# A change to a kernel

A Trainium2 kernel in Tile for eight cores. Each change is traced through the code before it is run; then its result is given, and at the end why.

## The inputs

From the reference program:

~~~python
kernel_name = 'mk_conv_preact_d2_conv_nchw96_a0aab5'
~~~

The reference program's inputs, by name, type and shape, before any split over the cores:

~~~text
x: bfloat16 [8, 96, 256, 256]
L0_conv_qkv_w: bfloat16 [288, 96, 1, 1]
L0_conv_qkv_dw_w: bfloat16 [288, 1, 3, 3]
L0_conv_proj_w: bfloat16 [96, 96, 1, 1]
L1_conv_w1: bfloat16 [24, 96]
L1_conv_gamma: bfloat16 [24]
L1_conv_beta: bfloat16 [24]
L1_conv_running_mean: bfloat16 [24]
L1_conv_running_var: bfloat16 [24]
L1_conv_w2: bfloat16 [864, 24]
L1_conv_b2: bfloat16 [864]
L1_conv_bias: bfloat16 [96]
~~~

## The kernel

This version passes the check below. Lines that stand in the diff are not repeated here, as marked.

~~~python
# ... lines 1 to 3 stand in the diff
from concourse import mybir
from concourse.libnrt import PhysicalAddress, get_dma_mask_from_physical, logical_to_physical_core_id
BF = mybir.dt.bfloat16
F32 = mybir.dt.float32
ALU = mybir.AluOpType
ACT = mybir.ActivationFunctionType
AX = mybir.AxisListType
B, C, H, W = 8, 96, 256, 256
NC = 8
RB = H // NC
PW = 262
XR = RB + 4
BR, BC = 8, 10
IR, IC = BR + 2, BC + 2
NI, NO = IR * IC, BR * BC
NRB, NJ = RB // BR, 26
NT = 2 * NJ
SZ = 240
def input_shard_spec():
    return {}
def kernel(tc, ins, outs):
    nc = tc.nc
# ... lines 26 to 31 stand in the diff
        for j in range(C):
            if i // 3 == j // 3:
                gmat_np[i, j] = 1.0 / (3 * NC)
    sel_np = np.zeros((C, 48), np.float32)
    for i in range(48):
        sel_np[48 + i, i] = 1.0
    hm_np = np.full((48, 48), -30000.0, np.float32)
    for i in range(48):
        for j in range(48):
            if i // 16 == j // 16:
                hm_np[i, j] = 0.0
    delta_np = np.zeros((24, 81), np.float32)
    for t in range(9):
        delta_np[:, t * 9 + t] = 1.0
    sbig_np = np.zeros((9, SZ), np.float32)
    for t in range(9):
        sbig_np[t, 96 + (t // 3) * IC + (t % 3)] = 1.0
    cm_np = np.ones((NO, 1), np.float32)
# ... lines 50 to 55 stand in the diff
    packed = np.zeros((128, 1024), np.float32)
# ... lines 57 to 69 stand in the diff
        tc.sbuf_pool(name="small", bufs=2) as sp,
        tc.psum_pool(name="pbig", bufs=3) as pb,
# ... lines 72 to 86 stand in the diff
            a = sp.tile(shape, F32, name="rq_a", tag=f"rqa{shape[1]}")
            y = sp.tile(shape, F32, name="rq_y", tag=f"rqy{shape[1]}")
            nc.vector.tensor_scalar(out=t[:], in0=v.bitcast(I32), scalar1=1, scalar2=None, op0=ALU.logical_shift_right)
            nc.vector.tensor_scalar(out=y[:].bitcast(I32), in0=t[:], scalar1=-1.0, scalar2=float(0x5F3759DF), op0=ALU.mult, op1=ALU.add)
            for i in range(3):
# ... lines 92 to 97 stand in the diff
        nc.sync.dma_start(out=hmask[:], in_=d_mask[bass.ds(pid, 1), :, :].rearrange("o p f -> (o p) f"))
        ys = [cp.tile([NI, C, NT], BF, name=f"y{i}") for i in range(2)]
        lflat = ys[0][:].rearrange("p c t -> p (c t)")
        lpos = [0]
        def lview(shape):
            n = int(np.prod(shape[1:]))
            v = lflat[: shape[0], lpos[0] : lpos[0] + n]
            lpos[0] += n + n % 2
            return v.rearrange("p (a b) -> p a b", a=shape[1]) if len(shape) == 3 else v
        def k(name, rows=None):
            p0, r, n = cols[name]
            return tb[: (rows or r), p0 : p0 + n]
        identb = cp.tile([128, 128], BF, name="identb")
        nc.vector.tensor_copy(out=identb[:], in_=k("ident"))
        sbig = cp.tile([9, SZ], BF, name="sbig")
        nc.vector.tensor_copy(out=sbig[:], in_=k("sbig"))
        wn = lview([C, 3, C])
        qw = ins["L0_conv_qkv_w"].rearrange("o i a b -> o (i a b)")
        dn = lview([C, 3, 9])
        dw = ins["L0_conv_qkv_dw_w"].rearrange("o i a b -> o (i a b)")
        for src, dst in ((qw, wn), (dw, dn)):
            for g in range(2):
                nc.sync.dma_start(out=dst[0:48, g, :], in_=src[48 * g : 48 * g + 48, :])
                nc.sync.dma_start(out=dst[48:96, g, :], in_=src[96 + 48 * g : 96 + 48 * g + 48, :])
            nc.sync.dma_start(out=dst[:, 2, :], in_=src[192:288, :])
        pn = lview([C, C])
        nc.sync.dma_start(out=pn[:], in_=ins["L0_conv_proj_w"].rearrange("o i a b -> o (i a b)"))
        w1n = lview([24, C])
        nc.sync.dma_start(out=w1n[:], in_=ins["L1_conv_w1"][:, :])
        w2n = lview([C, 9, 24])
        nc.sync.dma_start(out=w2n[:], in_=ins["L1_conv_w2"].rearrange("(c t) j -> c t j", t=9))
        b2n = lview([C, 9])
        nc.sync.dma_start(out=b2n[:], in_=ins["L1_conv_b2"].rearrange("(c t) -> c t", t=9))
        vecs = lview([24, 4])
        for i, n in enumerate(("gamma", "beta", "running_mean", "running_var")):
            nc.sync.dma_start(out=vecs[:, i : i + 1], in_=ins["L1_conv_" + n].rearrange("(p o) -> p o", o=1))
        biasb = lview([C, 1])
        nc.sync.dma_start(out=biasb[:], in_=ins["L1_conv_bias"].rearrange("(p o) -> p o", o=1))
        dvrow = lview([1, C * 9])
        nc.sync.dma_start(out=dvrow[:], in_=dw[192:288, :].flatten().rearrange("(o n) -> o n", o=1))
        bias = cp.tile([C, 1], F32, name="bias")
        nc.vector.tensor_copy(out=bias[:], in_=biasb[:])
        vf = cp.tile([24, 4], F32, name="vf")
        nc.vector.tensor_copy(out=vf[:], in_=vecs[:])
        bna = cp.tile([24, 1], F32, name="bna")
        bnc = cp.tile([24, 1], F32, name="bnc")
        nc.vector.tensor_scalar(out=bnc[:], in0=vf[:, 3:4], scalar1=1e-5, scalar2=None, op0=ALU.add)
        rsqrt(bna[:], bnc[:], [24, 1])
        nc.vector.tensor_tensor(out=bna[:], in0=bna[:], in1=vf[:, 0:1], op=ALU.mult)
        nc.vector.tensor_tensor(out=bnc[:], in0=bna[:], in1=vf[:, 2:3], op=ALU.mult)
        nc.vector.tensor_tensor(out=bnc[:], in0=vf[:, 1:2], in1=bnc[:], op=ALU.subtract)
        def pe_t(dst, src, kk, m):
            pt = ps.tile([128, 512], F32, name="pt", tag="s")
            nc.tensor.matmul(pt[:m, :kk], lhsT=src, rhs=identb[:kk, :kk], start=True, stop=True)
            nc.vector.tensor_copy(out=dst, in_=pt[:m, :kk])
        wT = cp.tile([C, 3, C], BF, name="wT")
        dwT = cp.tile([9, 3, C], BF, name="dwT")
        for g in range(3):
            pe_t(wT[:, g, :], wn[:, g, :], C, C)
            pe_t(dwT[:, g, :], dn[:, g, :], C, 9)
        projT = cp.tile([48, 2, C], BF, name="projT")
        for g in range(2):
# ... lines 160 to 166 stand in the diff
        pe_t(b2T[:], b2n[:], C, 9)
        ones1 = cp.tile([1, 128], BF, name="ones1")
        nc.vector.memset(ones1[:], 1.0)
        dwb = cp.tile([97, 9, C], BF, name="dwb")
        for i in range(2):
            pt = ps.tile([128, 512], F32, name="pt", tag="s")
            nc.tensor.matmul(pt[:97, :432], lhsT=ones1[:, :97], rhs=dvrow[:, 432 * i : 432 * i + 432], start=True, stop=True)
            nc.vector.tensor_copy(out=dwb[:, :, 48 * i : 48 * i + 48].rearrange("p t v -> p v t"),
                                  in_=pt[:97, :432].rearrange("p (v t) -> p v t", t=9))
        def toeplitz(dst, rhs, nch):
            per = 512 // nch
            o = 0
            while o < NO:
                pt = pb.tile([128, 2, 512], F32, name="mm", tag="mm")
                n = min(2 * per, NO - o)
                for i in range(n):
                    r, cc = divmod(o + i, BC)
                    s = 96 - (r * IC + cc)
                    nc.tensor.matmul(pt[:NI, i // per, (i % per) * nch : (i % per + 1) * nch],
                                     lhsT=sbig[:, s : s + NI], rhs=rhs, start=True, stop=True)
                if n == 2 * per:
                    evac(dst[:, :, o : o + n].rearrange("p c (b i) -> p b i c", b=2),
                         pt[:NI, :, : per * nch].rearrange("p b (i c) -> p b i c", c=nch), n * nch)
                else:
                    for b0 in range(0, n, per):
                        m = min(per, n - b0)
                        evac(dst[:, :, o + b0 : o + b0 + m].rearrange("p c i -> p i c"),
                             pt[:NI, b0 // per, : m * nch].rearrange("p (i c) -> p i c", c=nch), m * nch)
                o += n
        T = cp.tile([NI, 3 * C * NO + 48], BF, name="T")
        nc.vector.memset(T[:, 3 * C * NO :], 0.0)
        for g in range(3):
            toeplitz(T[:, g * C * NO : (g + 1) * C * NO].rearrange("p (c o) -> p c o", o=NO), dwT[:, g, :], C)
# ... lines 200 to 224 stand in the diff
            a = cp.tile([48, C], BF, name=f"attn{g}")
            nc.vector.memset(a[:], 0.0)
            Ag.append(a)
        mcol = [cp.tile([C, 97], F32, name=f"mcol{i}") for i in range(2)]
        for m in mcol:
            nc.vector.memset(m[:], 0.0)
        def allgather(dst, src, nm):
            with tc.collective(replica_groups=group, shared_outs=[dst], sems=1, stream=nm) as cc:
# ... lines 233 to 239 stand in the diff
            pt = ps.tile([128, 512], F32, name="pt", tag="s")
            nc.tensor.matmul(pt[:C, 0:2], lhsT=k("gmat"), rhs=s[:, 0:2], start=True, stop=True)
            nc.vector.tensor_copy(out=s[:, 2:4], in_=pt[:C, 0:2])
            nc.vector.tensor_tensor(out=s[:, 5:6], in0=s[:, 2:3], in1=s[:, 2:3], op=ALU.mult)
            nc.vector.tensor_tensor(out=s[:, 5:6], in0=s[:, 3:4], in1=s[:, 5:6], op=ALU.subtract)
# ... lines 245 to 255 stand in the diff
            nc.vector.tensor_copy(out=ms[:, 0:1], in_=mv[:, 0:1])
            nc.vector.tensor_tensor(out=ms[:, 1:2], in0=mv[:, 0:1], in1=mv[:, 0:1], op=ALU.mult)
            nc.vector.tensor_tensor(out=ms[:, 1:2], in0=ms[:, 1:2], in1=mv[:, 1:2], op=ALU.add)
# ... lines 259 to 276 stand in the diff
            wrf = sp.tile([C, 3, C], F32, name="wrf", bufs=1)
            nc.vector.tensor_scalar(out=wrf[:], in0=wT[:], scalar1=s[:, 4:5], scalar2=None, op0=ALU.mult)
            mc = mcol[0]
            nc.vector.tensor_scalar(out=mc[:, 96:97], in0=s[:, 2:3], scalar1=-1.0, scalar2=None, op0=ALU.mult)
            pt = ps.tile([128, 512], F32, name="pt", tag="s")
            nc.tensor.matmul(pt[:97, : 3 * C], lhsT=mc[:], rhs=wrf[:].rearrange("p g c -> p (g c)"), start=True, stop=True)
            wr = sp.tile([97, 3, C], BF, name="wr")
            nc.vector.tensor_copy(out=wr[0:C, :, :], in_=wrf[:])
            nc.vector.tensor_copy(out=wr[96:97, :, :], in_=pt[96:97, : 3 * C].rearrange("p (g c) -> p g c", g=3))
# ... lines 286 to 313 stand in the diff
            zv = z[:, : NT * C].rearrange("p (t c) -> p t c", c=C)
            for c0 in range(0, C, 16):
                pt = pb.tile([128, 2, 512], F32, name="mm", tag="mm")
                for i in range(16):
                    o = base + (c0 + i) * NO
                    nc.tensor.matmul(pt[:, i // 8, (i % 8) * NT : (i % 8 + 1) * NT], lhsT=Tt[:, o : o + 128],
                                     rhs=y[:, c0 + i, :], start=True, stop=True)
                evac(zv[:, :, c0 : c0 + 16].rearrange("p t (b i) -> p b i t", b=2),
                     pt[:NO, :, : 8 * NT].rearrange("p b (i t) -> p b i t", t=NT), 16 * NT)
            return z
        def from_blocks(z, h, put, rls=(0, 1)):
            for rl in rls:
                rb = 2 * h + rl
                for j0, n in ((0, 9), (9, 9), (18, 8)):
                    wd = n * BC
                    pt = pb.tile([128, 2, 1024], BF, name="mmt", tag="mm")
                    pv = pt[:, 0, : BR * wd].rearrange("p (r w) -> p r w", r=BR)
                    for i in range(n):
                        t = rl * NJ + j0 + i
# ... lines 333 to 381 stand in the diff
                nc.tensor.matmul(pt[:C, 0, :512], lhsT=d["wv"][:, t, :],
                                 rhs=xa[:, dy : dy + RB + 2 : RB + 1, dx : dx + W],
# ... lines 384 to 394 stand in the diff
            nc.vector.tensor_reduce(out=g2[:], in_=d["gal"][:].rearrange("p r f -> p f r"), axis=AX.X, op=ALU.add)
            sm = sp.tile([C, 16], F32, name="sm")
            nc.vector.tensor_scalar(out=sm[:, 8:10], in0=g2[:, 48:98:49], scalar1=1e-24, scalar2=None, op0=ALU.max)
            rsqrt(sm[:, 10:12], sm[:, 8:10], [C, 2])
            for g in range(2):
                ri = sm[:, 10 + g : 11 + g]
                gs = sp.tile([C, 48], F32, name="gsc", bufs=1)
                nc.vector.tensor_scalar(out=gs[:], in0=g2[:, 49 * g : 49 * g + 48], scalar1=ri, scalar2=None, op0=ALU.mult)
                pt = ps.tile([128, 512], F32, name="pt", tag="s")
                nc.tensor.matmul(pt[:48, :48], lhsT=gs[:], rhs=k("sel"), start=True, stop=True)
                r4 = sm[0:48, 4 * g + 1 : 4 * g + 2]
                nc.vector.tensor_scalar(out=r4, in0=ri[0:48], scalar1=0.25, scalar2=None, op0=ALU.mult)
                lg = sp.tile([48, 48], F32, name="lg", bufs=1)
                nc.vector.scalar_tensor_tensor(out=lg[:], in0=pt[:48, :48], scalar=r4, in1=k("hm"), op0=ALU.mult, op1=ALU.add)
                mx = sm[0:48, 4 * g + 2 : 4 * g + 3]
                nc.vector.tensor_reduce(out=mx, in_=lg[:], axis=AX.X, op=ALU.max, negate=True)
                su = sm[0:48, 4 * g + 3 : 4 * g + 4]
                nc.scalar.activation(out=lg[:], in_=lg[:], func=ACT.Exp, bias=mx, scale=1.0, accum_out=su)
                nc.vector.reciprocal(out=su, in_=su)
                nc.vector.tensor_scalar(out=Ag[g][:, 48 * g : 48 * g + 48], in0=lg[:], scalar1=su, scalar2=None, op0=ALU.mult)
            pt = ps.tile([128, 512], F32, name="pt", tag="s")
            for g in range(2):
# ... lines 417 to 496 stand in the diff
                    n = 0
                    for r in range(1, NC):
# ... lines 499 to 537 stand in the diff
~~~

## The check

Each version is built for the chip and then run in the instruction-level simulator with its race detector on. The run must end, and the outputs must be finite and agree with the reference within bounds. A version can fail by a data race, a semaphore race, a deadlock, NaN or inf, wrong values, a read of memory that it has not written, or a refusal by the build. The simulator fills memory that was never written with NaN and refuses most reads of bytes that still belong to an earlier tile. Tile gives a tile its slot at its first write; tiles of one tag take their slots in the order in which the code first writes them, while other ready work may be reordered; a deadlock over slots is found when the kernel is built.

## Change 1, to the kernel above

~~~diff
--- before.py
+++ after.py
@@ -1,3 +1,4 @@
+import ml_dtypes
 import numpy as np
 import concourse.bass as bass
 import concourse.tile as tile
@@ -26,6 +27,7 @@
     x, out = ins["x"], outs[0]
     group = [list(range(NC))]
     pid = nc.sync.partition_id()
+    pid_a = nc.scalar.partition_id()
     ident_np = np.eye(128, dtype=np.float32)
     gmat_np = np.zeros((C, C), np.float32)
     for i in range(C):
@@ -50,6 +52,9 @@
     for p in range(NO):
         if p % BC >= 6:
             cm_np[p, 0] = 0.0
+    ctr_np = np.zeros((9, C), np.float32)
+    ctr_np[4, :] = 1.0
+    ones9_np = np.ones((C, 9), np.float32)
     mask_np = np.ones((NC, 128, 2), np.float32)
     mask_np[0, :, 0] = 0.0
     mask_np[7, :, 1] = 0.0
@@ -57,13 +62,19 @@
     cols = {}
     pos = 0
     for name, arr in (("ident", ident_np), ("gmat", gmat_np), ("sel", sel_np), ("hm", hm_np),
-                      ("delta", delta_np), ("sbig", sbig_np), ("cm", cm_np)):
+                      ("delta", delta_np), ("sbig", sbig_np), ("cm", cm_np),
+                      ("ctr", ctr_np), ("ones9", ones9_np)):
         packed[: arr.shape[0], pos : pos + arr.shape[1]] = arr
         cols[name] = (pos, arr.shape[0], arr.shape[1])
         pos += arr.shape[1]
     packed = packed[:, :pos].copy()
     d_packed = nc.inline_tensor(packed, name="k_consts")
     d_mask = nc.inline_tensor(mask_np, name="k_masks")
+    rows_np = np.zeros((NC, XR, PW), np.float32)
+    rows_np[:, :, 1:257] = 1.0
+    rows_np[0, 0:2] = 0.0
+    rows_np[7, XR - 2 :] = 0.0
+    d_rows = nc.inline_tensor(rows_np.reshape(NC, XR * PW).astype(ml_dtypes.bfloat16), name="k_rows")
     stage = [nc.dram_tensor(f"k_stage{b}", [C, H * W], BF) for b in range(B)]
     with (
         tc.sbuf_pool(name="const", bufs=1) as cp,
@@ -72,15 +83,32 @@
         tc.psum_pool(name="psmall", bufs=1) as ps,
     ):
         load = {"v": 0.0, "a": 0.0}
-        def evac(o, i, n, only=None):
-            cv, ca = n / 0.96 + 75, n / 1.2 + 60
-            e = only or ("v" if load["v"] + cv <= load["a"] + ca else "a")
-            if e == "v":
+        bg = []
+        later = []
+        def tick():
+            if bg:
+                bg.pop(0)()
+        def drain_bg():
+            while bg:
+                bg.pop(0)()
+        def flush():
+            while later:
+                later.pop(0)()
+        def evac(o, i, n, add=None, half=False):
+            tick()
+            cv, ca = n / (1.92 if half else 0.96) + 70, n / 1.2 + 55
+            if load["v"] + cv <= load["a"] + ca:
                 load["v"] += cv
-                nc.vector.tensor_copy(out=o, in_=i)
+                if add is None:
+                    nc.vector.tensor_copy(out=o, in_=i)
+                else:
+                    nc.vector.tensor_scalar(out=o, in0=i, scalar1=add, scalar2=None, op0=ALU.add)
             else:
                 load["a"] += ca
-                nc.scalar.copy(out=o, in_=i)
+                if add is None:
+                    nc.scalar.copy(out=o, in_=i)
+                else:
+                    nc.scalar.activation(out=o, in_=i, func=ACT.Identity, bias=add, scale=1.0)
         I32 = mybir.dt.int32
         def rsqrt(dst, v, shape):
             t = sp.tile(shape, I32, name="rq_i", tag=f"rqi{shape[1]}")
@@ -92,6 +120,17 @@
                 nc.vector.tensor_tensor(out=a[:], in0=y[:], in1=y[:], op=ALU.mult)
                 nc.vector.scalar_tensor_tensor(out=a[:], in0=a[:], scalar=-0.5, in1=v, op0=ALU.mult, op1=ALU.mult)
                 nc.vector.scalar_tensor_tensor(out=dst if i == 2 else y[:], in0=a[:], scalar=1.5, in1=y[:], op0=ALU.add, op1=ALU.mult)
+        xas = [cp.tile([97, XR, PW], BF, name=f"xa{i}") for i in range(3)]
+        def x_load(b):
+            xa = xas[b % 3]
+            st[b]["xa"] = xa
+            nc.sync.dma_start(out=xa[0:C, 2 : 2 + RB, 1:257], in_=x[b, :, bass.ds(pid * RB, RB), :])
+            nc.sync.dma_start(out=xa[0:C, 0:2, 1:257], in_=x[b, :, bass.ds((pid * RB + (H - 2)) % H, 2), :])
+            nc.sync.dma_start(out=xa[0:C, XR - 2 : XR, 1:257], in_=x[b, :, bass.ds((pid * RB + RB) % H, 2), :])
+        st = [dict() for _ in range(B)]
+        for i in range(3):
+            nc.scalar.dma_start(out=xas[i][96:97, :, :].rearrange("p r w -> p (r w)"), in_=d_rows[bass.ds(pid_a, 1), :])
+        x_load(0)
         tb = cp.tile([128, pos], F32, name="tb")
         nc.sync.dma_start(out=tb[:], in_=d_packed[:, :])
         hmask = cp.tile([128, 2], F32, name="hmask")
@@ -160,7 +199,7 @@
             pe_t(projT[:, g, :], pn[:, 48 * g : 48 * g + 48], C, 48)
         w1T = cp.tile([C, 24], F32, name="w1T")
         pe_t(w1T[:], w1n[:], 24, C)
-        w2T = cp.tile([24, 9, C], F32, name="w2T")
+        w2T = cp.tile([24, 9, C], BF, name="w2T")
         for t in range(9):
             pe_t(w2T[:, t, :], w2n[:, t, :], C, 24)
         b2T = cp.tile([9, C], F32, name="b2T")
@@ -200,25 +239,15 @@
         T2 = cp.tile([NI, C * NO + 48], BF, name="T2")
         nc.vector.memset(T2[:, C * NO :], 0.0)
         zs = [cp.tile([NO, NT * C + 32], BF, name=f"z{i}") for i in range(2)]
-        xbs = [cp.tile([97, 13 * NI + 8], BF, name=f"xb{i}") for i in range(2)]
+        xbs = [cp.tile([97, NJ * NI + 8], BF, name=f"xb{i}") for i in range(2)]
         for z in zs:
             nc.vector.memset(z[:, NT * C :], 0.0)
         for xb in xbs:
-            nc.vector.memset(xb[:, 13 * NI :], 0.0)
+            nc.vector.memset(xb[:, NJ * NI :], 0.0)
         rot = {"y": 0, "z": 0, "xb": 0}
         def nxt(lst, key):
             rot[key] += 1
             return lst[rot[key] % len(lst)]
-        xas = []
-        for i in range(3):
-            xa = cp.tile([97, XR, PW], BF, name=f"xa{i}")
-            nc.vector.memset(xa[:, :, 0:1], 0.0)
-            nc.vector.memset(xa[:, :, 257:PW], 0.0)
-            nc.vector.memset(xa[96:97, :, 1:257], 1.0)
-            for r0, m in ((0, 0), (XR - 2, 1)):
-                nc.vector.tensor_scalar(out=xa[96:97, r0 : r0 + 2, 1:257], in0=xa[96:97, r0 : r0 + 2, 1:257],
-                                        scalar1=hmask[96:97, m : m + 1], scalar2=None, op0=ALU.mult)
-            xas.append(xa)
         vT = cp.tile([C, RB + 2, W], BF, name="vT")
         Ag = []
         for g in range(2):
@@ -233,7 +262,6 @@
                 (recv,) = cc.sems
                 inc = cc.remote_dma_broadcast_einops(dst, src, remote_sem=recv, repeat="R p f -> S p R f")
                 cc.wait_inc(recv, inc, acquire=[dst])
-        st = [dict() for _ in range(B)]
         def group_stats(all8, tag):
             s = sp.tile([C, 8], F32, name="gs" + tag)
             nc.vector.tensor_reduce(out=s[:, 0:2], in_=all8.rearrange("p r f -> p f r"), axis=AX.X, op=ALU.add)
@@ -245,11 +273,12 @@
             nc.vector.tensor_scalar(out=s[:, 5:6], in0=s[:, 5:6], scalar1=1e-5, scalar2=None, op0=ALU.add)
             rsqrt(s[:, 4:5], s[:, 5:6], [C, 1])
             return s
-        def band_stats(src, tag):
-            bs = sp.tile([C, 16, 6], F32, name="bs" + tag, bufs=1)
-            for i in range(16):
+        def stat_pieces(bs, src):
+            def piece(i):
                 nc.vector.bn_stats(out=bs[:, i, :], in_=src(i))
-            load["v"] += 16 * (512 / 0.96 + 70)
+                load["v"] += 512 / 0.96 + 70
+            return piece
+        def stat_end(bs, tag):
             mv = sp.tile([C, 2], F32, name="mv" + tag)
             ms = sp.tile([C, 2], F32, name="ms" + tag)
             nc.vector.bn_aggr(out=mv[:], in_=bs[:].rearrange("p a b -> p (a b)"))
@@ -259,18 +288,23 @@
             return ms
         def S1(b):
             d = st[b]
-            xa = xas[b % 3]
-            d["xa"] = xa
-            nc.sync.dma_start(out=xa[0:C, 2 : 2 + RB, 1:257], in_=x[b, :, bass.ds(pid * RB, RB), :])
-            nc.sync.dma_start(out=xa[0:C, 0:2, 1:257], in_=x[b, :, bass.ds((pid * RB + (H - 2)) % H, 2), :])
-            nc.sync.dma_start(out=xa[0:C, XR - 2 : XR, 1:257], in_=x[b, :, bass.ds((pid * RB + RB) % H, 2), :])
-            for r0, m in ((0, 0), (XR - 2, 1)):
-                nc.vector.tensor_scalar(out=xa[0:C, r0 : r0 + 2, 1:257], in0=xa[0:C, r0 : r0 + 2, 1:257],
-                                        scalar1=hmask[0:C, m : m + 1], scalar2=None, op0=ALU.mult)
-            ms = band_stats(lambda i: xa[0:C, 2 + 2 * i : 4 + 2 * i, 1:257], "x")
-            al = sp.tile([C, NC, 2], F32, name="alx")
-            allgather(al[:], ms[:], "ag1")
-            d["alx"] = al
+            xa = d["xa"]
+            bs = sp.tile([C, 16, 6], F32, name="bsx", bufs=1)
+            piece = stat_pieces(bs, lambda i: xa[0:C, 2 + 2 * i : 4 + 2 * i, 1:257])
+            def begin():
+                nc.vector.memset(xa[0:C, :, 0:1], 0.0)
+                nc.vector.memset(xa[0:C, :, 257:PW], 0.0)
+                for r0, m in ((0, 0), (XR - 2, 1)):
+                    nc.vector.tensor_scalar(out=xa[0:C, r0 : r0 + 2, 1:257], in0=xa[0:C, r0 : r0 + 2, 1:257],
+                                            scalar1=hmask[0:C, m : m + 1], scalar2=None, op0=ALU.mult)
+            def end():
+                ms = stat_end(bs, "x")
+                al = sp.tile([C, NC, 2], F32, name="alx")
+                d["alx"] = al
+                later.append(lambda: allgather(al[:], ms[:], "ag1"))
+            bg.append(begin)
+            bg.extend([lambda i=i: piece(i) for i in range(16)])
+            bg.append(end)
         def fold(b):
             d = st[b]
             s = group_stats(d["alx"][:], "x")
@@ -286,28 +320,51 @@
             wv = sp.tile([97, 9, C], BF, name="wv", bufs=1)
             nc.vector.tensor_tensor(out=wv[:], in0=dwb[:], in1=wr[:, 2:3, :].to_broadcast([97, 9, C]), op=ALU.mult)
             d["wr"], d["wv"] = wr, wv
-        def xblocks(xa, rb, j0):
+        def xblocks(xa, rb, sub=None):
             xb = nxt(xbs, "xb")
-            w = xa[:, 1 + BR * rb : 1 + BR * rb + IR, BC * j0 : BC * j0 + IC]
-            src = bass.AP(w.tensor, w.offset, [list(w.ap[0]), [BC, 13], [PW, IR], [1, IC]])
-            nc.gpsimd.tensor_copy(out=xb[:, : 13 * NI].rearrange("p (j r c) -> p j r c", r=IR, c=IC), in_=src)
+            p = 97 if sub is None else C
+            w = xa[0:p, 1 + BR * rb : 1 + BR * rb + IR, 0:IC]
+            src = bass.AP(w.tensor, w.offset, [list(w.ap[0]), [BC, NJ], [PW, IR], [1, IC]])
+            dst = xb[0:p, : NJ * NI].rearrange("p (j r c) -> p j r c", r=IR, c=IC)
+            if sub is None:
+                nc.gpsimd.tensor_copy(out=dst, in_=src)
+            else:
+                nc.gpsimd.tensor_scalar(out=dst, in0=src, scalar1=sub, scalar2=None, op0=ALU.subtract)
             return xb
-        def to_blocks(xa, h, rhs):
+        GR = ((0, 10), (10, 10), (20, 6))
+        def to_blocks(xa, h, rhss):
+            yl = [nxt(ys, "y") for _ in rhss]
+            for rl in range(2):
+                xb = xblocks(xa, 2 * h + rl)
+                for i0, n in GR:
+                    t = NJ * rl + i0
+                    for y, rhs in zip(yl, rhss):
+                        pt = pb.tile([128, 2, 512], F32, name="mm", tag="mm")
+                        for i in range(n):
+                            nc.tensor.matmul(pt[:, i // 5, (i % 5) * C : (i % 5 + 1) * C],
+                                             lhsT=xb[:, (i0 + i) * NI : (i0 + i) * NI + 128], rhs=rhs, start=True, stop=True)
+                        if n == 10:
+                            evac(y[:, :, t : t + 10].rearrange("p c (b i) -> p b i c", b=2),
+                                 pt[:NI, :, : 5 * C].rearrange("p b (i c) -> p b i c", c=C), n * C)
+                        else:
+                            evac(y[:, :, t : t + 6].rearrange("p c (b i) -> p b i c", b=2),
+                                 pt[:NI, :, : 3 * C].rearrange("p b (i c) -> p b i c", c=C), n * C)
+            flush()
+            return yl
+        def to_blocks_raw(xa, h, mean):
             y = nxt(ys, "y")
-            for ch in range(4):
-                xb = xblocks(xa, 2 * h + ch // 2, 13 * (ch % 2))
-                for i0, n in ((0, 10), (10, 3)):
-                    pt = pb.tile([128, 2, 512], F32, name="mm", tag="mm")
+            for rl in range(2):
+                xb = xblocks(xa, 2 * h + rl, mean)
+                for i0, n in ((0, 20), (20, 6)):
+                    t = NJ * rl + i0
+                    m = n // 2
+                    pt = pb.tile([128, 2, 1024], BF, name="mmt", tag="mm")
                     for i in range(n):
-                        nc.tensor.matmul(pt[:, i // 5, (i % 5) * C : (i % 5 + 1) * C],
-                                         lhsT=xb[:, (i0 + i) * NI : (i0 + i) * NI + 128], rhs=rhs, start=True, stop=True)
-                    t = 13 * ch + i0
-                    if n == 10:
-                        evac(y[:, :, t : t + 10].rearrange("p c (b i) -> p b i c", b=2),
-                             pt[:NI, :, : 5 * C].rearrange("p b (i c) -> p b i c", c=C), n * C)
-                    else:
-                        evac(y[:, :, t : t + n].rearrange("p c i -> p i c"),
-                             pt[:NI, 0, : n * C].rearrange("p (i c) -> p i c", c=C), n * C)
+                        nc.tensor.transpose(pt[:, i // m, (i % m) * C : (i % m + 1) * C],
+                                            xb[0:C, (i0 + i) * NI : (i0 + i) * NI + 128], identb[:C, :C])
+                    evac(y[:, :, t : t + n].rearrange("p c (b i) -> p b i c", b=2),
+                         pt[:NI, :, : m * C].rearrange("p b (i c) -> p b i c", c=C), n * C)
+            flush()
             return y
         def conv_blocks(y, Tt, base):
             z = nxt(zs, "z")
@@ -333,49 +390,50 @@
                         nc.tensor.transpose(pv[:, :, BC * i : BC * (i + 1)], z[:, t * C : t * C + 128], identb[:NO, :NO])
                     wv = min(wd, W - BC * j0)
                     put(rb, BC * j0, wv, pv[:C, :, :wv])
-        def S2qk(b):
+        def gram(gsb, g, h, z):
+            zv = z[:, : NT * C].rearrange("p (t c) -> p t c", c=C)
+            nc.vector.tensor_scalar(out=zv[:, NJ - 1 : NT : NJ, :], in0=zv[:, NJ - 1 : NT : NJ, :],
+                                    scalar1=k("cm"), scalar2=None, op0=ALU.mult)
+            pg = ps.tile([128, 512], F32, name="pg", tag="g")
+            for t in range(NT):
+                nc.tensor.matmul(pg[:, :C], lhsT=z[:, t * C : t * C + 128], rhs=z[:, t * C : t * C + C],
+                                 start=(t == 0), stop=(t == NT - 1))
+                if t % 16 == 15:
+                    tick()
+            o = gsb[:, g * C : (g + 1) * C]
+            if h == 0:
+                nc.vector.tensor_copy(out=o, in_=pg[:C, :C])
+            else:
+                nc.vector.tensor_tensor(out=o, in0=pg[:C, :C], in1=o, op=ALU.add)
+        def S2(b, hook):
             d = st[b]
             xa = d["xa"]
-            fold(b)
+            wr = d["wr"]
             gsb = sp.tile([C, 2 * C], F32, name="gsb", bufs=1)
-            def gram(g, h, z):
-                zv = z[:, : NT * C].rearrange("p (t c) -> p t c", c=C)
-                nc.vector.tensor_scalar(out=zv[:, NJ - 1 : NT : NJ, :], in0=zv[:, NJ - 1 : NT : NJ, :],
-                                        scalar1=k("cm"), scalar2=None, op0=ALU.mult)
-                pg = ps.tile([128, 512], F32, name="pg", tag="g")
-                for t in range(NT):
-                    nc.tensor.matmul(pg[:, :C], lhsT=z[:, t * C : t * C + 128], rhs=z[:, t * C : t * C + C],
-                                     start=(t == 0), stop=(t == NT - 1))
-                o = gsb[:, g * C : (g + 1) * C]
-                if h == 0:
-                    nc.vector.tensor_copy(out=o, in_=pg[:C, :C])
-                else:
-                    nc.vector.tensor_tensor(out=o, in0=pg[:C, :C], in1=o, op=ALU.add)
-            units = [(g, h) for h in range(2) for g in range(2)]
-            ya, za = {}, {}
-            for i in range(len(units) + 2):
-                if i < len(units):
-                    g, h = units[i]
-                    ya[i] = to_blocks(xa, h, d["wr"][:, g, :])
-                if 1 <= i <= len(units):
-                    g, h = units[i - 1]
-                    za[i - 1] = conv_blocks(ya[i - 1], T, g * C * NO)
-                if i >= 2:
-                    g, h = units[i - 2]
-                    gram(g, h, za[i - 2])
-            gp = sp.tile([C, 2, 49], F32, name="gp")
+            qk = [wr[:, 0, :], wr[:, 1, :]]
+            y = to_blocks(xa, 0, qk)
+            za = [conv_blocks(y[g], T, g * C * NO) for g in range(2)]
+            y = to_blocks(xa, 1, qk)
+            for g in range(2):
+                gram(gsb, g, 0, za[g])
+            za = [conv_blocks(y[g], T, g * C * NO) for g in range(2)]
+            yv = to_blocks(xa, 0, [wr[:, 2, :]])
+            for g in range(2):
+                gram(gsb, g, 1, za[g])
+            gp = sp.tile([C, 2, 49], F32, name="gp", bufs=1)
             gv = gsb[:].rearrange("p (g c) -> p g c", g=2)
             nc.vector.tensor_copy(out=gp[:, :, 0:48], in_=gv[:, :, 0:48])
             for g in range(2):
                 nc.vector.tensor_tensor(out=gv[:, g, :], in0=gv[:, g, :], in1=k("ident", C)[:, :C], op=ALU.mult)
             nc.vector.tensor_reduce(out=gp[:, :, 48:49], in_=gv, axis=AX.X, op=ALU.add)
             gal = sp.tile([C, NC, 98], F32, name="gal", bufs=1)
-            allgather(gal[:], gp[:].rearrange("p g c -> p (g c)"), "ag2")
             d["gal"] = gal
-        def S2v(b):
-            d = st[b]
-            xa = d["xa"]
-            ya = [to_blocks(xa, h, d["wr"][:, 2, :]) for h in range(2)]
+            later.append(lambda: allgather(gal[:], gp[:].rearrange("p g c -> p (g c)"), "ag2"))
+            yv += to_blocks(xa, 1, [wr[:, 2, :]])
+            drain_bg()
+            za = [conv_blocks(yv[0], T, 2 * C * NO)]
+            hook()
+            za.append(conv_blocks(yv[1], T, 2 * C * NO))
             pt = pb.tile([128, 2, 512], F32, name="mm", tag="mm")
             for t in range(9):
                 dy, dx = divmod(t, 3)
@@ -384,11 +442,10 @@
                                  start=(t == 0), stop=(t == 8))
             evac(vT[:, 0 : RB + 2 : RB + 1, :], pt[:C, 0, :512].rearrange("p (a w) -> p a w", a=2), 512)
             def put(rb, c0, n, src):
-                evac(vT[:, 1 + BR * rb : 1 + BR * rb + BR, c0 : c0 + n], src, n * BR)
-            za = [conv_blocks(ya[h], T, 2 * C * NO) for h in range(2)]
+                evac(vT[:, 1 + BR * rb : 1 + BR * rb + BR, c0 : c0 + n], src, n * BR, half=True)
             for h in range(2):
                 from_blocks(za[h], h, put)
-        def S3(b):
+        def S3a(b):
             d = st[b]
             xa = d["xa"]
             g2 = sp.tile([C, 98], F32, name="g2", bufs=1)
@@ -417,80 +474,112 @@
                 nc.tensor.matmul(pt[:C, :C], lhsT=Ag[g][:], rhs=projT[:, g, :], start=(g == 0), stop=(g == 1))
             pT = sp.tile([C, C], BF, name="pT")
             nc.vector.tensor_copy(out=pT[:], in_=pt[:C, :C])
+            d["pT"] = pT
+        def S3b(b):
+            d = st[b]
+            xa, pT = d["xa"], d["pT"]
             vf_ = vT[:].rearrange("p r w -> p (r w)")
             rows = RB + 2
-            for r0 in range(0, rows, 2):
+            bs = sp.tile([C, 16, 6], F32, name="bsy", bufs=1)
+            piece = stat_pieces(bs, lambda i: xa[0:C, 2 + 2 * i : 4 + 2 * i, 1:257])
+            def unit(r0):
                 pt = pb.tile([128, 2, 512], F32, name="mm", tag="mm")
                 nc.tensor.matmul(pt[:C, 0, :512], lhsT=pT[:], rhs=vf_[:, r0 * W : (r0 + 2) * W], start=True, stop=True)
-                for i in range(2):
-                    rr = r0 + i
-                    if rr == 0 or rr == rows - 1:
-                        sc = hmask[0:C, 0:1] if rr == 0 else hmask[0:C, 1:2]
-                        nc.vector.scalar_tensor_tensor(out=xa[0:C, 1 + rr, 1:257], in0=pt[:C, 0, i * W : (i + 1) * W], scalar=sc,
-                                                       in1=xa[0:C, 1 + rr, 1:257], op0=ALU.mult, op1=ALU.add)
-                    elif r0 == 0 or r0 == rows - 2:
-                        nc.vector.tensor_tensor(out=xa[0:C, 1 + rr, 1:257], in0=pt[:C, 0, i * W : (i + 1) * W],
-                                                in1=xa[0:C, 1 + rr, 1:257], op=ALU.add)
-                    elif i == 0:
-                        nc.vector.tensor_tensor(out=xa[0:C, 1 + rr : 3 + rr, 1:257],
-                                                in0=pt[:C, 0, :512].rearrange("p (a w) -> p a w", a=2),
-                                                in1=xa[0:C, 1 + rr : 3 + rr, 1:257], op=ALU.add)
-            load["v"] += 17 * (512 / 0.96 + 75)
-            ms = band_stats(lambda i: xa[0:C, 2 + 2 * i : 4 + 2 * i, 1:257], "y")
-            al = sp.tile([C, NC, 2], F32, name="aly")
-            allgather(al[:], ms[:], "ag3")
-            d["aly"] = al
-        def S4(b):
+                load["v"] += 512 / 0.96 + 75
+                if 0 < r0 < rows - 2:
+                    nc.vector.tensor_tensor(out=xa[0:C, 1 + r0 : 3 + r0, 1:257],
+                                            in0=pt[:C, 0, :512].rearrange("p (a w) -> p a w", a=2),
+                                            in1=xa[0:C, 1 + r0 : 3 + r0, 1:257], op=ALU.add)
+                else:
+                    for i in range(2):
+                        rr = r0 + i
+                        o = xa[0:C, 1 + rr, 1:257]
+                        p_ = pt[:C, 0, i * W : (i + 1) * W]
+                        if rr in (0, rows - 1):
+                            sc = hmask[0:C, 0:1] if rr == 0 else hmask[0:C, 1:2]
+                            nc.vector.scalar_tensor_tensor(out=o, in0=p_, scalar=sc, in1=o, op0=ALU.mult, op1=ALU.add)
+                        else:
+                            nc.vector.tensor_tensor(out=o, in0=p_, in1=o, op=ALU.add)
+                if r0 >= 2:
+                    piece(r0 // 2 - 1)
+            def end():
+                ms = stat_end(bs, "y")
+                al = sp.tile([C, NC, 2], F32, name="aly")
+                d["aly"] = al
+                later.append(lambda: allgather(al[:], ms[:], "ag3"))
+            bg.extend([lambda r0=r0: unit(r0) for r0 in range(0, rows, 2)])
+            bg.append(end)
+        def S4w(b):
             d = st[b]
             xa = d["xa"]
             s = group_stats(d["aly"][:], "y")
-            dg = sp.tile([C, C], F32, name="dg", bufs=1)
-            nc.vector.tensor_scalar(out=dg[:], in0=k("ident", C)[:, :C], scalar1=s[:, 4:5], scalar2=None, op0=ALU.mult)
-            mc = mcol[1]
-            nc.vector.tensor_scalar(out=mc[:, 96:97], in0=s[:, 2:3], scalar1=-1.0, scalar2=None, op0=ALU.mult)
-            pt = ps.tile([128, 512], F32, name="pt", tag="s")
-            nc.tensor.matmul(pt[:97, :C], lhsT=mc[:], rhs=dg[:], start=True, stop=True)
-            nw = sp.tile([97, C], BF, name="nw")
-            nc.vector.tensor_copy(out=nw[0:C, :], in_=dg[:])
-            nc.vector.tensor_copy(out=nw[96:97, :], in_=pt[96:97, :C])
-            ya = [to_blocks(xa, h, nw[:]) for h in range(2)]
+            d["s"] = s
+            mean, rs = s[:, 2:3], s[:, 4:5]
             pooled = sp.tile([C, 1], F32, name="pooled")
-            nc.vector.tensor_scalar(out=pooled[:], in0=s[:, 0:1], scalar1=1.0 / NC, scalar2=s[:, 2:3], op0=ALU.mult, op1=ALU.subtract)
-            nc.vector.tensor_tensor(out=pooled[:], in0=pooled[:], in1=s[:, 4:5], op=ALU.mult)
+            nc.vector.tensor_scalar(out=pooled[:], in0=s[:, 0:1], scalar1=1.0 / NC, scalar2=mean, op0=ALU.mult, op1=ALU.subtract)
+            nc.vector.tensor_tensor(out=pooled[:], in0=pooled[:], in1=rs, op=ALU.mult)
             pt = ps.tile([128, 512], F32, name="pt", tag="s")
             nc.tensor.matmul(pt[:24, 0:1], lhsT=w1T[:], rhs=pooled[:], start=True, stop=True)
             h1 = sp.tile([24, 1], F32, name="h1")
             nc.vector.tensor_scalar(out=h1[:], in0=pt[:24, 0:1], scalar1=bna[:], scalar2=bnc[:], op0=ALU.mult, op1=ALU.add)
             nc.vector.tensor_scalar(out=h1[:], in0=h1[:], scalar1=-1.0, scalar2=80.0, op0=ALU.mult, op1=ALU.min)
             nc.scalar.activation(out=h1[:], in_=h1[:], func=ACT.Exp)
+            pm = sp.tile([C, 2], F32, name="pm")
+            nc.vector.tensor_scalar(out=pm[:], in0=hmask[0:C, :], scalar1=-1.0, scalar2=1.0, op0=ALU.mult, op1=ALU.add)
+            nc.vector.tensor_scalar(out=pm[:], in0=pm[:], scalar1=mean, scalar2=None, op0=ALU.mult)
+            for i, r in ((0, 1), (1, XR - 2)):
+                nc.vector.tensor_scalar(out=xa[0:C, r, 1:257], in0=xa[0:C, r, 1:257], scalar1=pm[:, i : i + 1], scalar2=None, op0=ALU.add)
+            nc.vector.tensor_scalar(out=xa[0:C, :, 0:1], in0=xa[0:C, :, 0:1], scalar1=0.0, scalar2=mean, op0=ALU.mult, op1=ALU.add)
+            nc.vector.tensor_scalar(out=xa[0:C, :, 257:PW], in0=xa[0:C, :, 257:PW], scalar1=0.0, scalar2=mean, op0=ALU.mult, op1=ALU.add)
+            cst = sp.tile([C, 1], F32, name="cst")
+            nc.vector.tensor_tensor(out=cst[:], in0=mean, in1=bias[:], op=ALU.add)
+            d["cst"] = cst
+            dg = sp.tile([C, C], F32, name="dg", bufs=1)
+            nc.vector.tensor_scalar(out=dg[:], in0=k("ident", C)[:, :C], scalar1=rs, scalar2=None, op0=ALU.mult)
             nc.vector.tensor_scalar(out=h1[:], in0=h1[:], scalar1=1.0, scalar2=None, op0=ALU.add)
             nc.vector.reciprocal(out=h1[:], in_=h1[:])
-            hd = sp.tile([24, 9, 9], F32, name="hd", bufs=1)
-            nc.vector.tensor_scalar(out=hd[:].rearrange("p a b -> p (a b)"), in0=k("delta"), scalar1=h1[:], scalar2=None, op0=ALU.mult)
+            hd = sp.tile([24, 2, 81], BF, name="hd", bufs=1)
+            nc.vector.tensor_scalar(out=hd[:, 0, :], in0=k("delta"), scalar1=h1[:], scalar2=None, op0=ALU.mult)
+            nc.vector.scalar_tensor_tensor(out=hd[:, 1, :], in0=k("delta"), scalar=h1[:], in1=hd[:, 0, :], op0=ALU.mult, op1=ALU.subtract)
+            pr = ps.tile([128, 512], F32, name="pg", tag="g")
+            nc.tensor.matmul(pr[:9, :C], lhsT=k("ones9"), rhs=dg[:], start=True, stop=True)
+            rrow = sp.tile([9, C], F32, name="rrow", bufs=1)
+            nc.vector.tensor_copy(out=rrow[:], in_=pr[:9, :C])
             pt = ps.tile([128, 512], F32, name="pt", tag="s")
-            for t in range(9):
-                nc.tensor.matmul(pt[:9, :C], lhsT=hd[:, t, :], rhs=w2T[:, t, :], start=(t == 0), stop=(t == 8))
-            d2 = sp.tile([9, C], BF, name="d2")
-            nc.vector.tensor_tensor(out=d2[:], in0=pt[:9, :C], in1=b2T[:], op=ALU.add)
+            for i in range(18):
+                t = i // 2
+                nc.tensor.matmul(pt[:9, :C], lhsT=hd[:, i % 2, 9 * t : 9 * t + 9], rhs=w2T[:, t, :], start=(i == 0), stop=(i == 17))
+            df = sp.tile([9, C], F32, name="df", bufs=1)
+            nc.vector.tensor_tensor(out=df[:], in0=pt[:9, :C], in1=b2T[:], op=ALU.add)
+            nc.vector.tensor_tensor(out=df[:], in0=df[:], in1=rrow[:], op=ALU.mult)
+            d2 = sp.tile([9, C], BF, name="d2", bufs=1)
+            nc.vector.tensor_tensor(out=d2[:], in0=df[:], in1=k("ctr"), op=ALU.add)
             toeplitz(T2[:, : C * NO].rearrange("p (c o) -> p c o", o=NO), d2[:], C)
+        def image(xa):
+            return xa[0:C].rearrange("p r w -> p (r w)")[:, : RB * W].rearrange("p (r w) -> p r w", w=W)
+        def S4(b, hook):
+            d = st[b]
+            xa = d["xa"]
+            cst = d["cst"]
+            oi = image(xa)
+            ya = [to_blocks_raw(xa, h, d["s"][:, 2:3]) for h in range(2)]
             za = [conv_blocks(ya[h], T2, 0) for h in range(2)]
-            for h in range(2):
-                for rl in range(2):
-                    q = 2 * h + rl
-                    o = sp.tile([C, BR, W], BF, name="o", bufs=1)
-                    def put(rb, c0, n, src, o=o):
-                        nc.vector.scalar_tensor_tensor(
-                            out=o[:, :, c0 : c0 + n], in0=src, scalar=bias[:],
-                            in1=xa[0:C, 2 + BR * rb : 2 + BR * rb + BR, 1 + c0 : 1 + c0 + n], op0=ALU.add, op1=ALU.add)
-                        load["v"] += n * BR / 0.96 + 75
-                    from_blocks(za[h], h, put, (rl,))
-                    send(b, q, o)
+            def put(rb, c0, n, src):
+                evac(oi[:, BR * rb : BR * rb + BR, c0 : c0 + n], src, n * BR, add=cst[:], half=True)
+            from_blocks(za[0], 0, put)
+            hook()
+            from_blocks(za[1], 1, put)
+            drain_bg()
+            flush()
+            send(b)
         pend = []
-        HB = BR * W
-        def collect(last=False):
+        BW = RB * W
+        def phys(logical):
+            return int(logical_to_physical_core_id(logical))
+        def collect():
             if not pend:
                 return
-            b, half, cc = pend.pop()
+            b, cc = pend.pop()
             (recv,) = cc.sems
             for arm in tc.SwitchCoreId([mybir.EngineType.Pool], n=128):
                 if arm.logical % NC == 0:
@@ -499,39 +588,52 @@
                         src = arm.logical - arm.logical % NC + r
                         n += bin(get_dma_mask_from_physical(phys(src), arm.pa.phys)).count("1")
                     cc.wait_inc(recv, n, acquire=[stage[b][:, :]])
-                    ov = out[b].rearrange("c (r h) w -> c r (h w)", r=NC)[:, 1:, half * HB : (half + 1) * HB]
-                    sv = stage[b].rearrange("c (r n) -> c r n", r=NC)[:, 1:, half * HB : (half + 1) * HB]
-                    nc.gpsimd.dma_start(out=ov, in_=sv)
-        def phys(logical):
-            v = logical_to_physical_core_id(logical)
-            return v if isinstance(v, int) else int(v)
-        def send(b, half, o):
+                    nc.gpsimd.dma_start(out=out[b].rearrange("c h w -> c (h w)")[:, BW:], in_=stage[b][:, BW:])
+        def send(b):
+            xi = image(st[b]["xa"]).rearrange("p r w -> p (r w)")
             collect()
-            with tc.collective(replica_groups=group, shared_outs=[stage[b][:, :]], sems=1, stream="send", alternate_barrier_sems=True) as cc:
+            with tc.collective(replica_groups=group, shared_outs=[stage[b][:, :]], sems=1, stream="send",
+                               alternate_barrier_sems=True) as cc:
                 (recv,) = cc.sems
                 for arm in tc.SwitchCoreId([mybir.EngineType.Pool], n=128):
                     r = arm.logical % NC
                     if r == 0:
                         cc.wait_entry_barrier(synchronizes=[stage[b][:, :]])
-                        nc.gpsimd.dma_start(out=out[b, :, half * BR : (half + 1) * BR, :], in_=o[:])
+                        nc.gpsimd.dma_start(out=out[b, :, 0:RB, :], in_=image(st[b]["xa"]))
                     else:
                         p = phys(arm.logical - r)
                         pa = PhysicalAddress.from_phys(p, node_id=arm.node_id_4)
-                        off = r * RB * W + half * HB
-                        cc.remote_dma(stage[b][:, off : off + HB], o[:].rearrange("p r w -> p (r w)"), remote_sem=recv,
-                                      pid=pa.pnc, routing_id=pa.rid,
+                        cc.remote_dma(stage[b][:, r * BW : (r + 1) * BW], xi, remote_sem=recv, pid=pa.pnc, routing_id=pa.rid,
                                       dma_engine_mask=get_dma_mask_from_physical(arm.pa.phys, p))
-            pend.append((b, half, cc))
+            pend.append((b, cc))
         S1(0)
-        for i in range(B + 2):
-            if i >= 2:
-                S4(i - 2)
+        drain_bg()
+        flush()
+        fold(0)
+        for i in range(B + 1):
+            if i + 1 < B:
+                x_load(i + 1)
+            if i >= 1:
+                S3b(i - 1)
+            if i < B:
+                S2(i, (lambda: S4w(i - 1)) if i else (lambda: None))
+            else:
+                drain_bg()
+                flush()
+                S4w(i - 1)
             if i + 1 < B:
                 S1(i + 1)
-            if i < B:
-                S2qk(i)
-            if 1 <= i <= B:
-                S3(i - 1)
-            if i < B:
-                S2v(i)
+            def pre():
+                if i + 1 < B:
+                    drain_bg()
+                    flush()
+                    fold(i + 1)
+                if i < B:
+                    S3a(i)
+            if i >= 1:
+                S4(i - 1, pre)
+            else:
+                drain_bg()
+                flush()
+                pre()
         collect()
~~~

### Trace

1. Hunks in order.
- `ml_dtypes` import and `pid_a` on the scalar queue.
- Constants `ctr`, `ones9` and `k_rows` [8, 9432] BF.
- `evac` gains `tick`, `add` and `half`; lists `bg` and `later` appear.
- `xas` moves up, with row 96 loaded by DMA; `x_load(0)` is early.
- `w2T` becomes BF; `xbs` grows to 26*120+8 = 3128 columns.
- `band_stats` is split into pieces; `S1`, `S3b` queue work in `bg`.
- `xblocks` covers 26 blocks; `to_blocks` takes several rhs; `to_blocks_raw` transposes in tag "mm".
- `S2`, `S3a`, `S3b`, `S4w` and `S4` are reordered. Output is written into `image(xa)`, and tile "o" goes.
- One `send` per batch; a new main loop.

2. Constants: width is 128+96+48+48+81+240+1 = 642, plus 96+9 = 747, under 1024. `k("ctr")` gives 9 rows and `k("ones9")` gives 96 rows by 9. Both fit.

3. Who writes `xa` before its first read? Row 96 comes whole (36*262 elements) from `k_rows`, with columns 0 and 257.. zero, and rows 0..1 on core 0 and 34..35 on core 7 zero. Rows 0..95 get columns 1..256 from the three DMAs of `x_load`. Columns 0 and 257..261 are memset in `begin`, which is queued first in `bg`. S1(0) is drained before `fold(0)`; S1(i+1) is drained in `pre` before S2(i+1). Every byte is written.

4. `xblocks`: the last column is 25*10+11 = 261 < 262; rows for rb=3 are 25..34. The last lhsT slice is 3000..3127, whose tail 3120..3127 is memset once and never overwritten. With `sub`, row 96 is not written, but the transpose reads `xb[0:C]`. GpSimd touches only SBUF here.

5. Does `bg` complete before its results are used? S3b(i-1) queues 17 units and `end`, 18 items. `to_blocks(xa, 0, qk)` makes 2*3*2 = 12 evacs, so 12 ticks. The two `conv_blocks` make 12 more. `end` runs at tick 18 and puts ag3 in `later`. The next `to_blocks` flushes it, long before `hook()` runs `S4w`, which reads `aly`. `drain_bg()` therefore finds an empty list and no allgather is stranded. ag2 is appended before `yv += to_blocks(...)`, which flushes it before `S3a` reads `gal`. ag1 is covered by `drain_bg(); flush(); fold(i + 1)`. At i=B the explicit drain and flush precede `S4w`.

6. Does S2(i) overwrite `vT` while units of batch i-1 still read it? The first `vT` write follows `drain_bg()`, and in fact follows tick 18. S3b(i-1) also needs `pT`, which S3a(i-1) made in the previous trip.

7. Pieces: unit r0 writes rows 1+r0 and 2+r0, then piece r0/2-1 reads rows r0 and r0+1. For r0=2 that is rows 2,3, with row 2 from unit 0. For r0=16, rows 16,17. For r0=32, piece 15 reads rows 32,33, row 33 being written by this unit. All 16 pieces are covered.

8. PSUM slots: "mm" holds three tiles of 4096 bytes, 6 banks, plus "s" and "g" at one each, 8 in all. `mmt` [2,1024] BF is again 4096 bytes; 10*96*2 = 1920 bytes fits a bank. A tick inside `evac` writes a unit tile after the outer tile's matmuls, and its add comes before the outer copy. Two are live out of three, and the unit waits on nothing of the outer tile's copy. A tick inside `gram` could only put a matmul in another bank than "g", so the open group there keeps its bits. No cycle.

9. Tile rotation: `ys` serves q,k for h=0, is read by `conv_blocks`, then serves h=1, then the two v halves. `zs` is used up by `gram` before the next pair is made. In S4, `hook` runs with `za[1]` pending, but `fold` and `S3a` use neither `ys` nor `zs`. In S2 the hook writes T2, whose reads by the previous S4 come earlier in the code.

10. `image(xa)` overlays 8192 of 9432 elements on the input. Is any input read after it? Both `to_blocks_raw` calls precede the first `put`, and Tile's access history orders those reads before the writes. The residual no longer reads `xa`. The next `x_load` into that buffer is two trips later, after `send`; Tile sees both accesses. Padding columns are memset again by `begin`, and row 96 is outside the image.

11. S4 arithmetic. Blocks hold x-mean; d2 = dynamic*rs + 1 at tap 4; `cst` = mean + bias. `ones9`.T @ dg gives rs per column on 9 rows. So the sum is x + bias + the convolution of the normalised x. Zero padding needs the pad to equal the mean: rows 1 and 34 get (1-hmask)*mean on top of masked zeros, columns 0 and 257.. become mean. The BF rounding of mean leaves only a small remainder. `hd` in high and low BF halves against w2T (BF inputs) keeps h1 precise, with start at i=0 and stop at 17. The residual now carries a BF weight near 1, an error of about 2^-9 at most, comparable to BF output rounding.

12. Operands: `evac` with `add` reads one PSUM input and a [C,1] fp32 scalar; ACT takes the bias as a pointer operand. `df` adds PSUM and SBUF; the ops with two SBUF inputs start at partition 0. The SBUF outputs may be BF.

13. Space, padded to 32 bytes. Const: xa 3*18880 = 56640, ys 19968, T 46176, T2 15456, z 20096, xb 2*6272 = 12544, vT 17408, tb 3008, giving 191296. Small consts: 160+736+5728+384+832 = 7840, giving 199136. Pool "small": rsqrt 384, stats 1408, wrf+wr+wv 4032, gsb+gp+gal+g2 4736, sm+gsc+lg+pT 896, pooled/h1/pm/cst 256, dg+hd 736, rrow+df+d2 960, giving 13408. Total 212544 against 208 KiB = 212992, the usable size the Trainium skill's SBUF page gives as approximate. Margin a few hundred bytes. The same sum before the change is 211776, so the growth is 768 and still fits.

14. `send`: `collect()` waits for the previous batch before opening the next collective, as one pending entry. Each source sends one `remote_dma`, and n counts its mask bits over r=1..7, so count and increments agree. The stage slices r*BW..(r+1)*BW are disjoint; core 0's own rows 0..31 go direct, and `collect` copies columns BW.. only.

15. Weighing: no fault followed from any step. The riskiest new access is the output overlay on `xa`, closed by both `to_blocks_raw` calls standing before the first `put`. The ag3 flush is closed by tick 18 of S2, and the remaining doubts are the narrow space margin and the residual's rounding. The forecast is that the version passes.

Verdict before the run: it passes the check (chance of passing: 79 in 100).

### Result

The version read memory that it had not written, or went out of bounds.

~~~text
concourse.bass_interp.WorkerFailure: Worker process crashed during simulation: 1 (exit code 1), 2 (exit code 1), 3 (exit code 1), 4 (exit code 1), 5 (exit code 1), 6 (exit code 1), 7 (exit code 1), 8 (exit code 1)
Worker 1 raised RuntimeError: Attempt to read data for psum tensor mm_672 (id: 52) accessed memory that's potentially conflicting with
- mm_636 (line 342, id: 49)
(The other workers' errors are in this exception's `raised`, and on stderr.)
~~~

## Trying a fix

The message says that a read of PSUM tensor mm_672 (id 52) met bytes that still belong to mm_636 (id 49). Counted from the hunk header, line 342 is the "mm" tile in `to_blocks`. Change 1 gave `GR` a last group of n = 6. Its matmuls still place block i at `i // 5`: blocks 0..4 in bank 0, block 5 in bank 1, columns 0..95. The `else` branch now reads `: 3 * C` of both banks, so columns 96..287 of bank 1 were never written by this tile and keep the slot's older data; blocks 3 and 4 are missed as well. A repair must write and read one split. Dividing by `n // 2` when writing suits both evacuations. `to_blocks_raw` already uses m, and `conv_blocks` and `toeplitz` match their reads, so no other printed place has the slip.

~~~diff
--- before.py
+++ after.py
@@ -342,5 +342,6 @@
                         pt = pb.tile([128, 2, 512], F32, name="mm", tag="mm")
                         for i in range(n):
-                            nc.tensor.matmul(pt[:, i // 5, (i % 5) * C : (i % 5 + 1) * C],
+                            m = n // 2
+                            nc.tensor.matmul(pt[:, i // m, (i % m) * C : (i % m + 1) * C],
                                              lhsT=xb[:, (i0 + i) * NI : (i0 + i) * NI + 128], rhs=rhs, start=True, stop=True)
                         if n == 10:
~~~

For n = 10, m is 5 and nothing moves. For n = 6, m is 3, so each bank receives exactly the 288 columns that the copy reads, in block order. No tile, slot, byte of SBUF or instruction is added. The remaining risk is a later fault that the early stop hid: rounding of the residual in bf16, or ordering of the one send per batch. Those weigh moderately; a pass is more likely than not. Chance of passing: 77 in 100.

The patched version passed the check.

The pass confirms that writing and reading `m` = 3 blocks per bank for n = 6 closes the refused read; the patched version was not run on a chip. It cures the fault: all six blocks now reach `y`, each in its place. Nothing is given up, since the rhs pairing, the grouping and both evacuations of the change stay and no order is added. The printed code shows no other place to mend.

## Why change 1 failed

The deciding rule stands in the check: the simulator refuses most reads of bytes that still belong to an earlier tile, and here the tiles of tag "mm" share three slots. In the earlier kernel n was 10 or 3, and the group of 3 was read from bank 0 alone, `pt[:NI, 0, : n * C]`, where `i // 5` had put it.

A chip would be harmed (not run): by the code, each group of 6 in `y` would hold blocks 0, 1, 2, 5 and two stale ones.

The trace in hindsight. No step compared `i // 5` with `: 3 * C`. Step 1 notes only that `to_blocks` "takes several rhs"; step 4 checks its lhsT slices, step 5 counts its evacs, and step 8 sizes its tiles, so the write indices were assumed to fit the evacuation. `to_blocks_raw`, with `i // m` and `: m * C`, stood printed beside it for contrast.

Two smaller slips. Step 11 bounds the rounding of a BF weight near 1 by about 2^-9; just above 1 the step is 2^-7, so the error reaches 2^-8. Step 10 puts the next `x_load` into the buffer two trips after the overlay; the overlay and `send(b)` run in trip b+1 and `x_load(b+3)` in trip b+2, one trip later. Neither of these changes the result, and the patched version passed with the code of both as it was.

To carry over. When a change regroups matmul outputs across PSUM banks, run the write index for the short last group and compare its columns, bank by bank, with those the evacuation reads.
